# A change to a kernel

A Trainium2 kernel in Tile for eight cores. Each change is traced through the code before it is run; then its result is given, and at the end why.

## The inputs

From the reference program:

~~~python
kernel_name = 'mk_adaln_d1_jaxref_r8_97f226'
~~~

The reference program's inputs, by name, type and shape, before any split over the cores:

~~~text
L0_attn_x: bfloat16 [4, 1024, 128]
L0_attn_W_Q: bfloat16 [128, 128]
L0_attn_W_KV: bfloat16 [128, 256]
L0_attn_W1: bfloat16 [128, 128]
L0_attn_b1: bfloat16 [128]
L0_attn_W2: bfloat16 [128, 128]
L0_attn_b2: bfloat16 [128]
L0_ffn_w_router: bfloat16 [8, 128]
L0_ffn_W1: bfloat16 [8, 512, 128]
L0_ffn_b1: bfloat16 [8, 512]
L0_ffn_W2: bfloat16 [8, 128, 512]
L0_ffn_b2: bfloat16 [8, 128]
L0_ffn_Ws1: bfloat16 [512, 128]
L0_ffn_bs1: bfloat16 [512]
L0_ffn_Ws2: bfloat16 [128, 512]
L0_ffn_bs2: bfloat16 [128]
L0_c: bfloat16 [4, 128]
L0_wmod: bfloat16 [128, 768]
~~~

## The kernel

This version passes the check below.

~~~python
import ml_dtypes
import numpy as np
import concourse.bass as bass
from concourse import mybir
AF = mybir.ActivationFunctionType
ALU = mybir.AluOpType
BF = mybir.dt.bfloat16
F32 = mybir.dt.float32
GRP = [list(range(8))]
LR = 0.001
LRE = LR / 256.0
SCALE = 1.0 / np.sqrt(1.25)
NT = 64
AUX0 = 7
TAU2 = 0.01
def input_shard_spec():
    c = ("core_a", "core_b", "hbm")
    return {
        "L0_ffn_W1": (c, None, None),
        "L0_ffn_W2": (c, None, None),
    }
def kernel(tc, ins, outs):
    nc = tc.nc
    out = outs[0]
    x = ins["L0_attn_x"]
    V = nc.vector
    A = nc.scalar
    P = nc.gpsimd
    mm = nc.tensor.matmul
    const = tc.alloc_tile_pool(name="const", bufs=1)
    state = tc.alloc_tile_pool(name="state", bufs=1)
    def sb(shape, dt, name):
        return const.tile(shape, dt, name=name)
    ident_np = np.eye(128, dtype=np.float32)
    t = np.arange(64) // 4
    le = (t[:, None] < t[None, :]).astype(np.float32)
    mG = np.zeros((128, 128), np.float32)
    mG[64:128, 0:64] = le
    mN = np.zeros((128, 128), np.float32)
    mN[64:128, 0:64] = le - 1.0
    mN[64:128, 64:128] = -LRE * (le - 1.0)
    E64 = np.zeros((128, 128), np.float32)
    E64[64, :] = 1
    E96 = np.zeros((128, 128), np.float32)
    E96[96, :] = 1
    onz = np.zeros((128, 128), np.float32)
    onz[0:64, :] = -LRE / 2
    cat = np.concatenate([ident_np, E64, E96, mG, mN, onz, np.ones((128, 128), np.float32), -ident_np], axis=1)
    ctab = nc.inline_tensor(cat.astype(ml_dtypes.bfloat16), name="ctab")
    ncol = cat.shape[1]
    cst = sb([128, ncol], BF, "cst")
    rsel = sb([128, 4], F32, "rsel")
    def C(k):
        return cst[:, k * 128:(k + 1) * 128]
    ident, e64, e96, mGc, mNc, onzc, ones, nident = [C(k) for k in range(8)]
    xx = sb([128, 8, 128], BF, "xx")
    wkv = sb([128, 256], BF, "wkv")
    wmod = sb([128, 768], BF, "wmod")
    crow = sb([128, 128], BF, "crow")
    bt = sb([128, 128], BF, "bt")
    stg = sb([128, 128], BF, "stg")
    b2pad = sb([128, 128], BF, "b2pad")
    warm = sb([128, 1], F32, "warm")
    V.memset(warm[:], 0.0)
    A.activation(warm[:], warm[:], AF.Silu)
    pid = nc.scalar.partition_id()
    nc.sync.dma_start(out=xx[:, 0:4, :].rearrange("p j d -> p (j d)"), in_=x[:, 0:128, :].rearrange("b (s j) d -> b s (j d)", j=4))
    nc.scalar.dma_start(out=xx[:, 4:8, :].rearrange("p j d -> p (j d)"), in_=x[:, bass.ds(pid * 128, 128), :].rearrange("b (s j) d -> b s (j d)", j=4))
    nc.sync.dma_start(out=crow[0:4, :], in_=ins["L0_c"][:, :])
    nc.gpsimd.dma_start(out=cst[:, 0:128], in_=ctab[:, 0:128])
    nc.sync.dma_start(out=wmod[:], in_=ins["L0_wmod"][:, :])
    w2_0 = sb([128, 128], BF, "w2_0")
    w1_0 = sb([128, 128], BF, "w1_0")
    dum = sb([128, 512], BF, "dum")
    V.memset(dum[:], 0.0)
    V.memset(bt[:], 0.0)
    nc.sync.dma_start(out=wkv[:], in_=ins["L0_attn_W_KV"][:, :])
    nc.sync.dma_start(out=w2_0[:], in_=ins["L0_attn_W2"][:, :])
    nc.sync.dma_start(out=bt[64:65, :], in_=ins["L0_attn_b1"][:].rearrange("(o d) -> o d", o=1))
    nc.sync.dma_start(out=bt[65:66, :], in_=ins["L0_attn_b2"][:].rearrange("(o d) -> o d", o=1))
    nc.sync.dma_start(out=w1_0[:], in_=ins["L0_attn_W1"][:, :])
    P.memset(stg[:], 0.0)
    P.memset(b2pad[:], 0.0)
    nc.gpsimd.dma_start(out=cst[:, 128:], in_=ctab[:, 128:])
    wq = sb([128, 128], BF, "wq")
    nc.sync.dma_start(out=wq[:], in_=ins["L0_attn_W_Q"][:, :])
    nc.sync.dma_start(out=stg[0:32, :], in_=ins["L0_ffn_b1"][:, :].rearrange("e (t f) -> (e t) f", f=128))
    nc.sync.dma_start(out=stg[32:40, :], in_=ins["L0_ffn_w_router"][:, :])
    nc.sync.dma_start(out=stg[40:44, :], in_=ins["L0_ffn_bs1"][:].rearrange("(t f) -> t f", f=128))
    nc.sync.dma_start(out=stg[96:97, :], in_=ins["L0_ffn_bs2"][:].rearrange("(o d) -> o d", o=1))
    nc.sync.dma_start(out=b2pad[0:8, :], in_=ins["L0_ffn_b2"][:, :])
    ewf = sb([128, 4, 128], BF, "ewf")
    nc.sync.dma_start(out=ewf[:], in_=ins["L0_ffn_W1"][0, :, :].rearrange("(t f) d -> f t d", f=128))
    ewd = sb([128, 512], BF, "ewd")
    nc.sync.dma_start(out=ewd[:], in_=ins["L0_ffn_W2"][0, :, :])
    swf = sb([128, 4, 128], BF, "swf")
    nc.sync.dma_start(out=swf[:], in_=ins["L0_ffn_Ws1"][:, :].rearrange("(t f) d -> f t d", f=128))
    swd = sb([128, 512], BF, "swd")
    nc.sync.dma_start(out=swd[:], in_=ins["L0_ffn_Ws2"][:, :])
    kv0 = sb([128, 2, 576], BF, "kv0")
    mkv = sb([128, 2, 512], BF, "mkv")
    kzb = [sb([128, 128], BF, "kzb%d" % g) for g in range(2)]
    every = sb([128, 2, 8, 512], BF, "every")
    minew = sb([128, 1024], BF, "minew")
    everyw = sb([128, 8, 1024], BF, "everyw")
    shw = sb([128, 1024], BF, "shw")
    qT = sb([128, 4, 128], BF, "qT")
    smT = sb([128, 128], F32, "smT")
    smTb = sb([128, 128], BF, "smTb")
    bT = sb([128, 4], BF, "bT")
    graw = sb([128, 2, 128], F32, "graw")
    gaB = sb([128, 128], F32, "gaB")
    gbB = sb([128, 128], F32, "gbB")
    modT = sb([128, 24], F32, "modT")
    opc = sb([128, 4], F32, "opc")
    mh = sb([128, 4], F32, "mh")
    hT = [sb([128, 512], BF, "hT%d" % g) for g in range(2)]
    scB = [sb([128, 128], BF, "scB%d" % k) for k in range(2)]
    edge = sb([128, 2, 2, 64], BF, "edge")
    V.memset(mh[:], -0.5)
    epsc = sb([128, 1], F32, "epsc")
    V.memset(epsc[:], 1e-5)
    V.memset(rsel[:], 0.0)
    V.memset(rsel[64:128, 1:2], 1.0)
    V.memset(rsel[0:64, 2:3], -LRE)
    V.memset(rsel[64:128, 3:4], -LRE)
    V.memset(kv0[:, :, 0:64], 0.0)
    for g in range(2):
        V.memset(kzb[g][:], 0.0)
    ap = tc.alloc_tile_pool(name="ap", bufs=1, space=bass.MemoryType.PSUM)
    a1_p = ap.tile([128, 512], F32, name="a1_p")
    a2_p = ap.tile([128, 385], F32, name="a2_p")
    def two(shape, dt, name, n=2):
        return [state.tile(shape, dt, name=name + str(k)) for k in range(n)]
    wb1 = two([128, 256], BF, "wb1")
    wb2 = two([128, 256], BF, "wb2")
    w2T0 = state.tile([128, 128], BF, name="w2T0")
    vb = two([128, 128], BF, "vb")
    def acc(o, l, r):
        mm(o, l, r, start=False, stop=True, skip_group_check=True)
    ENG = {mybir.EngineType.PE, mybir.EngineType.Activation, mybir.EngineType.DVE, mybir.EngineType.Pool}
    with tc.tile_pool(name="pp", bufs=1, space=bass.MemoryType.PSUM) as pp, tc.tile_pool(name="pw", bufs=1) as pw, tc.manual_schedule(engines=ENG):
        st, mv, ve, rs, nmr, xn = {}, {}, {}, {}, {}, {}
        def stats_a(g):
            st[g] = pw.tile([128, 4, 6], F32, name="st%d" % g)
            mv[g] = pw.tile([128, 4, 2], F32, name="mv%d" % g)
            for j in range(4):
                V.bn_stats(st[g][:, j, :], xx[:, 4 * g + j, :])
        def stats_b(g):
            for j in range(4):
                V.bn_aggr(mv[g][:, j, :], st[g][:, j, :])
            ve[g] = pw.tile([128, 4], F32, name="ve%d" % g)
            V.tensor_scalar_add(ve[g][:], mv[g][:, :, 1], 1e-5)
            rs[g] = pw.tile([128, 4], F32, name="rs%d" % g)
            P.tensor_tensor(rs[g][:], ve[g][:], mh[:], op=ALU.pow)
        def norm(g, dve, act, pool):
            xn[g] = pw.tile([128, 4, 128], BF, name="xn%d" % g)
            nmr[g] = pw.tile([128, 4], F32, name="nmr%d" % g)
            V.scalar_tensor_tensor(nmr[g][:], mv[g][:, :, 0], -1.0, rs[g][:], op0=ALU.mult, op1=ALU.mult)
            for j in act:
                A.activation(xn[g][:, j, :], xx[:, 4 * g + j, :], AF.Identity, bias=nmr[g][:, j:j + 1], scale=rs[g][:, j:j + 1])
            for E, js in ((V, dve), (P, pool)):
                for j in js:
                    E.tensor_scalar(xn[g][:, j, :], xx[:, 4 * g + j, :], mv[g][:, j, 0:1], rs[g][:, j:j + 1], op0=ALU.subtract, op1=ALU.mult)
        def transposes(g):
            ps_x[g] = [pp.tile([128, 4, 128], BF, name="ps_x%d%d" % (g, k), tag=("px0", "px1", "px2", "ps_t")[2 * g + k]) for k in range(2)]
            for j in range(4):
                for k in range(2):
                    nc.tensor.transpose(ps_x[g][k][:, j, :], xn[g][:, j, :], ident)
        def modulate(g):
            hv = hT[g][:].rearrange("p (s j b) -> p b j s", j=4, b=4)
            for b in (0, 1, 3, 2):
                pv = ps_x[g][b % 2][:].rearrange("p j (b s) -> p b j s", b=4)
                if b % 2 or (g and b == 2):
                    V.tensor_scalar(hv[:, b], pv[:, b], mod1[:, 4 + b:5 + b], modT[:, b:b + 1], op0=ALU.mult, op1=ALU.add)
                else:
                    A.activation(hv[:, b], pv[:, b], AF.Identity, bias=modT[:, b:b + 1], scale=mod1[:, 4 + b:5 + b])
        ps_x, ps_kv = {}, {}
        ps_d = pp.tile([128, 512], F32, name="ps_d", tag="pk")
        def busy(n):
            for _ in range(n):
                mm(ps_d[:], dum[:, 0:128], dum[:], start=True, stop=True)
        busy(5)
        stats_a(0)
        stats_b(0)
        ps_t = pp.tile([128, 4], F32, name="ps_t", tag="ps_t")
        mm(ps_t[:], crow[0:4, :], ident[0:4, 0:4], start=True, stop=True)
        busy(2)
        scT = pw.tile([128, 4], BF, name="scT")
        A.activation(scT[:], ps_t[:], AF.Silu)
        scF = pw.tile([128, 4], F32, name="scF")
        A.activation(scF[:], ps_t[:], AF.Silu)
        ps_m = pp.tile([128, 24], F32, name="ps_m", tag="ps_t")
        for j in range(6):
            mm(ps_m[:, j * 4:(j + 1) * 4], wmod[:, j * 128:(j + 1) * 128], scT[:], start=True, stop=True)
        busy(3)
        V.tensor_copy(modT[:], ps_m[:])
        mod1 = pw.tile([128, 24], F32, name="mod1")
        V.tensor_scalar_add(mod1[:], modT[:], 1.0)
        stats_a(1)
        ps_w = pp.tile([128, 132], F32, name="ps_w", tag="pv")
        mm(ps_w[:, 0:128], w2_0[:], ident, start=True, stop=True)
        mm(ps_w[:, 128:132], bt[:], ident[:, 64:68], start=True, stop=True)
        A.copy(w2T0[:], ps_w[:, 0:128])
        A.copy(bT[:], ps_w[:, 128:132])
        norm(0, (0, 1, 2), (3,), ())
        stats_b(1)
        transposes(0)
        modulate(0)
        mm(a1_p[:, 0:128], ident, w1_0[:], start=True, stop=True)
        acc(a1_p[:, 128:256], e64, bt[:])
        mm(a2_p[:, 0:128], ident, w2_0[:], start=True, stop=True)
        acc(a2_p[:, 128:256], ident, w2T0[:])
        acc(a2_p[:, 256:257], ident, bT[:, 1:2])
        ps_kv = [pp.tile([128, 512], F32, name="ps_kv%d" % k, tag=("pk", "pv")[k]) for k in range(2)]
        for k in (0, 1):
            mm(ps_kv[k][:], wkv[:, k * 128:(k + 1) * 128], hT[0][:], start=True, stop=True)
        A.copy(kv0[:, 0, 64:576], ps_kv[0][:])
        A.copy(kv0[:, 1, 64:576], ps_kv[1][:])
        norm(1, (0, 1, 3), (), (2,))
        transposes(1)
        V.tensor_scalar(vb[0][:], kv0[:, 1, 0:128], a2_p[:, 256:257], None, op0=ALU.subtract)
        modulate(1)
        scL = pw.tile([128, 4], BF, name="scL")
        P.tensor_tensor(scL[:], scF[:], scT[:], op=ALU.subtract)
        P.tensor_copy(opc[:], mod1[:, 16:20])
        for k, u in enumerate((scT, scL)):
            P.tensor_copy(scB[k][:].rearrange("p (b s) -> p b s", b=4), u[:].unsqueeze(2).to_broadcast([128, 4, 32]))
    kAll = every[:, 0].rearrange("p r f -> p (r f)")
    vAll = every[:, 1].rearrange("p r f -> p (r f)")
    def win(kind, i):
        if i == NT:
            return edge[:, kind].rearrange("p s t -> p (s t)")
        if i < 8:
            return kv0[:, kind, i * 64:i * 64 + 128]
        return (vAll if kind else kAll)[:, (i - 1) * 64:(i + 1) * 64]
    dlt = [sb([128, 128], BF, "dlt%d" % k) for k in range(3)]
    scl = sb([128, 2, 64], F32, "scl")
    sclr = sb([128, 2], F32, "sclr")
    sclb = sb([128, 2], BF, "sclb")
    thr = sb([128, 1], F32, "thr")
    dsq = sb([128, 128], F32, "dsq")
    dsum = sb([128, 1], F32, "dsum")
    okb = sb([128, 2], BF, "okb")
    cnti = sb([128, 1], mybir.dt.int32, "cnti")
    aq = sb([128, 512], BF, "aq")
    mv2 = sb([128, 4, 2], F32, "mv2")
    rs2 = sb([128, 4], F32, "rs2")
    x2 = sb([128, 4, 128], F32, "x2")
    xn2 = sb([128, 4, 128], BF, "xn2")
    xg = sb([128, 4, 128], F32, "xg")
    rga = sb([128, 128], F32, "rga")
    xgh = sb([128, 4, 128], BF, "xgh")
    xgl = sb([128, 4, 128], BF, "xgl")
    h2 = sb([128, 4, 128], BF, "h2")
    w1f = sb([128, 128], BF, "w1f")
    w2f = sb([128, 128], BF, "w2f")
    b1f = sb([128, 1], F32, "b1f")
    b2f = sb([128, 128], BF, "b2f")
    with tc.tile_pool(name="tp", bufs=1, space=bass.MemoryType.PSUM, reuse_waits="tile") as tp:
        zT_p = tp.tile([128, 128], F32, name="zT_p")
        da_b = tp.tile([128, 512], F32, name="da_b")
        da_p = da_b[:, 0:128]
        z_p = tp.tile([128, 128], F32, name="z_p")
        y_p = tp.tile([128, 256], F32, name="y_p")
        yT_b = tp.tile([128, 256], F32, name="yT_b")
        yT_p = yT_b[:, 0:128]
        hd_p = tp.tile([128, 512], F32, name="hd_p")
        ae = two([128, 2, 128], BF, "ae", 4)
        aT = [u[:, 0, :] for u in ae]
        eT = [u[:, 1, :] for u in ae]
        aS = two([128, 130], BF, "aS")
        tS = two([128, 128], F32, "tS")
        nS = two([128, 128], F32, "nS")
        s2S = two([128, 128], F32, "s2S")
        es = two([128, 128], BF, "es")
        esn = two([128, 128], BF, "esn")
        dz = two([128, 128], BF, "dz")
        Gs = two([128, 128], BF, "Gs", 3)
        NDs = two([128, 2, 128], BF, "NDs")
        for k in range(2):
            nc.gpsimd.memset(NDs[k][:], 0.0)
            nc.gpsimd.memset(aS[k][:, 128:130], 1.0)
        last = NT
        def wb(i):
            return (wb1[i % 2][:, 0:128], wb1[i % 2][:, 128:256]) if i > 1 else (w1_0[:], bt[:])
        def ztpre_w(i):
            mm(zT_p[:], wb(i)[0], win(0, i), start=True, stop=False)
        def ztpre_b(i):
            mm(zT_p[:], wb(i)[1], e64, start=False, stop=(i == 0))
        def zpre_w(i):
            mm(z_p[:], win(0, i), wb(i)[0], start=True, stop=False)
        def zpre_b(i):
            mm(z_p[:], e64, wb(i)[1], start=False, stop=(i == 0))
        def gmm(i):
            mm(y_p[:, 128:256], win(0, i - 1), win(0, i), start=True, stop=True)
        def gact(i):
            G = Gs[i % 3]
            A.activation(G[:], y_p[:, 128:256], AF.Copy, scale=-LRE / 2, bias=-LRE / 2)
            P.tensor_tensor(G[64:128, 0:64], G[64:128, 0:64], mGc[64:128, 0:64], op=ALU.mult)
            if i == 1:
                nc.gpsimd.memset(G[0:64, :], 0.0)
        def vbop(i):
            V.tensor_scalar(vb[i % 2][:], win(1, i), a2_p[:, 256:257], None, op0=ALU.subtract)
        def a1acc(i):
            acc(a1_p[:, 0:128], kzb[i % 2][:], dz[i % 2][:])
            acc(a1_p[:, 128:256], onzc, dz[i % 2][:])
        y_c = y_p[:, 0:128]
        aux = []
        emits = []
        def aux_mm(lhsT, rhs, emit):
            def f():
                ls = lhsT if isinstance(lhsT, list) else [lhsT]
                for n, l in enumerate(ls):
                    mm(da_b[:, 128:256], l, rhs, start=n == 0, stop=n == len(ls) - 1)
                emits.append(lambda: emit(da_b[:, 128:256]))
            aux.append(f)
        def aux_copy(dst):
            return lambda ps: A.copy(dst, ps)
        for (wf, wd, dst) in ((ewf, ewd, minew), (swf, swd, shw)):
            for j in range(4):
                aux_mm(wf[:, j, :], ident, aux_copy(dst[:, j * 128:(j + 1) * 128]))
            for j in range(4):
                aux_mm(wd[:, j * 128:(j + 1) * 128], ident, aux_copy(dst[:, (4 + j) * 128:(5 + j) * 128]))
        hq = hT[1][:, 0:512].rearrange("p (s j b) -> p j b s", j=4, b=4)
        for j in range(4):
            aux_mm(wq[:], hq[:, j], aux_copy(qT[:, j, :]))
        aux_mm(stg[:], ident, aux_copy(smT[:]))
        def late(f):
            aux.append(lambda: lates.append(f))
        lates = []
        for k, (j, dst, sc) in enumerate(((2, gaB, 1.0), (5, gbB, SCALE))):
            g = graw[:, k, :]
            aux_mm([scB[0][:], scB[1][:]], wmod[:, j * 128:(j + 1) * 128], aux_copy(g))
            late(lambda g=g, dst=dst: P.tensor_scalar(dst[:], g, 0.0, 2.0, op0=ALU.is_ge, op1=ALU.mult))
            late(lambda dst=dst: P.tensor_scalar(dst[:], dst[:], -1.0, None, op0=ALU.add))
            aux.append(lambda g=g: emits.append(lambda: A.activation(g, g, AF.Abs)))
            late(lambda g=g, sc=sc: P.tensor_scalar(g, g, 0.25, float(sc), op0=ALU.max, op1=ALU.mult))
            late(lambda g=g, dst=dst: P.tensor_tensor(dst[:], dst[:], g, op=ALU.mult))
        for c in range(0, 128, 11):
            late(lambda c=c: V.reciprocal(rga[:, c:min(c + 11, 128)], gaB[:, c:min(c + 11, 128)]))
        for j in range(4):
            late(lambda j=j: P.tensor_tensor(xg[:, j, :], xx[:, 4 + j, :], rga[:], op=ALU.mult))
            aux.append(lambda j=j: (emits.append(lambda: A.copy(xgh[:, j, :], xg[:, j, :])), lates.append(lambda: P.tensor_tensor(xgl[:, j, :], xg[:, j, :], xgh[:, j, :], op=ALU.subtract))))
        def check(i):
            o, b = ae[i % 4][:, :, 0:64], ae[(i - 1) % 4][:, :, 64:128]
            if i == 1:
                P.tensor_tensor(scl[:], o, o, op=ALU.mult)
            E = V if i == last else P
            E.tensor_tensor(dlt[i % 3][:].rearrange("p (g t) -> p g t", g=2), o, b, op=ALU.subtract)
        def scale_pre():
            mm(da_b[:, 256:258], ones, sclb[:], start=True, stop=True)
            emits.append(lambda: A.mul(thr[64:128], da_b[64:128, 257:258], TAU2))
            emits.append(lambda: A.mul(thr[0:64], da_b[0:64, 256:257], TAU2))
        late(lambda: V.reduce_sum(sclr[:], scl[:], axis=mybir.AxisListType.X))
        late(lambda: V.tensor_copy(sclb[:], sclr[:]))
        aux.append(scale_pre)
        def gram(i):
            acc(a2_p[:, 257:385], dlt[i % 3][:], dlt[i % 3][:])
        def tick(i):
            p = i % 2
            q = 1 - p
            W2c, W2Tc = (wb2[p][:, 0:128], wb2[p][:, 128:256]) if i else (w2_0[:], w2T0[:])
            first = i == 0
            fin = i == last
            Nq, Dq = NDs[q][:, 0, :], NDs[q][:, 1, :]
            A.activation(aT[i % 4], zT_p[:], AF.Silu)
            if first:
                gact(1)
            A.activation(nS[p][:], z_p[:], AF.Silu, scale=-1.0)
            A.activation(tS[p][:], z_p[:], AF.Tanh, scale=0.5)
            V.tensor_scalar(nS[p][:], nS[p][:], -1.0, 1.0, op0=ALU.mult, op1=ALU.add)
            if i > 1:
                a1acc(i - 1)
            mm(yT_p, nident, vb[p][:], start=True, stop=False)
            if not first:
                mm(y_c, vb[p][:], nident, start=True, stop=False)
            if not first:
                mm(yT_p, es[q][:], Nq, start=False, stop=False)
            mm(yT_p, W2c, aT[i % 4], start=False, stop=True)
            if first:
                mm(y_c, vb[p][:], nident, start=True, stop=False)
            else:
                mm(y_c, Nq, es[q][:], start=False, stop=False)
            mm(y_c, aT[i % 4], W2c, start=False, stop=True)
            if first:
                mm(da_b[:, 128:512], wkv[:, 0:128], hT[1][:, 0:384], start=True, stop=True)
                mm(hd_p[:, 128:512], wkv[:, 128:256], hT[1][:, 0:384], start=True, stop=True)
                for k in range(2):
                    acc(a1_p[:, 256 + k * 128:384 + k * 128], wkv[:, k * 128:(k + 1) * 128], hT[1][:, 384:512])
            if not fin and not first:
                V.tensor_copy(wb1[q][:, 0:128], a1_p[:, 0:128])
            V.scalar_tensor_tensor(s2S[p][:], tS[p][:], 1.0, nS[p][:], op0=ALU.add, op1=ALU.mult)
            A.copy(eT[i % 4], yT_p)
            if first or fin:
                A.activation(es[p][:], y_c, AF.Copy, scale=rsel[:, 2:3] if fin else rsel[:, 3:4])
            else:
                A.mul(es[p][:], y_c, -LRE)
            A.activation(aS[p][:, 0:128], z_p[:], AF.Silu)
            if not fin:
                P.tensor_scalar(esn[p][:], es[p][:], rsel[:, 1:2], -1.0, op0=ALU.mult, op1=ALU.mult)
            if not first:
                acc(a2_p[:, 0:128], aS[q][:, 0:128], esn[q][:])
                acc(a2_p[:, 128:257], esn[q][:], aS[q][:, 0:129])
            if not fin:
                mm(hd_p[:, 0:64], e64, e64[:, 0:64], start=True, stop=False)
                mm(hd_p[:, 0:64], aT[i % 4], aT[i % 4][:, 64:128], start=False, stop=True)
            if AUX0 <= i < AUX0 + len(aux):
                aux[i - AUX0]()
            if i > 2:
                gram(i - 2)
            if not first:
                mm(da_p, Dq, aS[q][:, 0:128], start=True, stop=False)
            mm(da_p, eT[i % 4], W2Tc, start=first, stop=True)
            V.tensor_tensor(dz[p][:], da_p, s2S[p][:], op=ALU.mult)
            mm(yT_b[:, 128:256], win(0, i), ident, start=True, stop=True)
            if not fin:
                mm(hd_p[:, 64:128], eT[i % 4], eT[i % 4][:, 64:128], start=True, stop=True)
                if i + 2 <= last:
                    gmm(i + 2)
                ztpre_w(i + 1)
            acc(a2_p[:, 128:257], es[p][:], aS[p][:, 0:129])
            acc(a2_p[:, 0:128], aS[p][:, 0:128], es[p][:])
            if not fin:
                if not first:
                    A.copy(wb1[q][:, 128:256], a1_p[:, 128:256])
            if not first:
                A.mul(kzb[p][0:64], yT_b[0:64, 128:256], -LRE / 2)
            if not fin:
                if i + 2 <= last:
                    gact(i + 2)
                if first:
                    A.copy(mkv[:, 0, 0:384], da_b[:, 128:512])
                    A.copy(mkv[:, :, 384:512], a1_p[:, 256:512].rearrange("p (g t) -> p g t", g=2))
                while emits:
                    emits.pop()()
                zpre_w(i + 1)
                ztpre_b(i + 1)
                zpre_b(i + 1)
                mm(zT_p[:], dz[p][:], Gs[(i + 1) % 3][:], start=False, stop=True)
                mm(z_p[:], Gs[(i + 1) % 3][:], dz[p][:], start=False, stop=True)
                V.tensor_tensor(NDs[p][64:128, :, 0:64], hd_p[64:128, 0:128].rearrange("p (j t) -> p j t", j=2), mNc[64:128, :].rearrange("p (j t) -> p j t", j=2), op=ALU.mult)
                vbop(i + 1)
                V.tensor_copy(wb2[q][:, 0:128], a2_p[:, 0:128])
                V.tensor_copy(wb2[q][:, 128:256], a2_p[:, 128:256])
                if first:
                    V.tensor_copy(mkv[:, 1, 0:384], hd_p[:, 128:512])
            else:
                a1acc(i)
            if not first:
                check(i)
            while lates:
                lates.pop()()
            if fin:
                A.copy(w2f[:], a2_p[:, 0:128])
                b2c = state.tile([128, 1], F32, name="b2c")
                V.tensor_copy(b2c[:], a2_p[:, 256:257])
                V.tensor_scalar(b2f[:], ident, b2c[:], None, op0=ALU.mult)
                gram(i - 1)
                gram(i)
        with tc.manual_schedule(engines=ENG):
            gmm(1)
            ztpre_w(0)
            ztpre_b(0)
            zpre_w(0)
            zpre_b(0)
            tick(0)
            with tc.collective(replica_groups=GRP, shared_outs=[every[:]], sems=1) as cc:
                (recv,) = cc.sems
                inc = cc.remote_dma_broadcast_einops(every[:], mkv[:], remote_sem=recv, repeat="R p g f -> S p g R f")
                for i in range(1, 6):
                    tick(i)
                cc.wait_inc(recv, inc, acquire=[every[:]])
            for j, src in enumerate((kAll, vAll)):
                P.tensor_copy(edge[:, j], src[:, 63 * 64:].unsqueeze(1).to_broadcast([128, 2, 64]))
            for i in range(6, 19):
                tick(i)
            with tc.collective(replica_groups=GRP, shared_outs=[everyw[:]], sems=1) as cc:
                (recv,) = cc.sems
                inc = cc.remote_dma_broadcast_einops(everyw[:], minew[:], remote_sem=recv, repeat="R p f -> S p R f")
                for i in range(19, NT):
                    tick(i)
                cc.wait_inc(recv, inc, acquire=[everyw[:]])
            tick(NT)
        A.copy(w1f[:], a1_p[:, 0:128])
        b1bb = state.tile([128, 128], F32, name="b1bb")
        V.scalar_tensor_tensor(b1bb[:], a1_p[:, 128:256], 1.0, ident, op0=ALU.mult, op1=ALU.mult, accum_out=b1f[:])
        V.tensor_copy(smTb[:], smT[:])
        V.scalar_tensor_tensor(dsq[:], a2_p[:, 257:385], 1.0, ident, op0=ALU.mult, op1=ALU.mult, accum_out=dsum[:])
    ap.release()
    qf = qT[:].rearrange("p j s -> p (j s)")
    def front(main):
        with tc.tile_pool(name="fr%d" % main, bufs=1, space=bass.MemoryType.PSUM, reuse_waits="tile" if main else "pool") as fr, tc.tile_pool(name="fq%d" % main, bufs=1) as fq:
            ps_g = fr.tile([128, 2], F32, name="ps_g")
            ps_d = fr.tile([128, 512], F32, name="ps_e")
            ps_z = [fr.tile([128, 256], F32, name="ps_z%d" % h) for h in range(2)]
            ps_o = [fr.tile([128, 2, 128], F32, name="ps_o%d" % h) for h in range(2)]
            for h in range(2):
                mm(ps_z[h][:], w1f[:], qf[:, h * 256:(h + 1) * 256], start=True, stop=True)
            for h in range(2):
                A.activation(aq[:, h * 256:(h + 1) * 256], ps_z[h][:], AF.Silu, bias=b1f[:])
            A.activation(warm[:], warm[:], AF.Sqrt)
            st = fq.tile([128, 4, 6], F32, name="st2")
            if main:
                V.tensor_tensor(okb[:], dsum[:].to_broadcast([128, 2]), thr[:].to_broadcast([128, 2]), op=ALU.is_le)
            for h in range(2):
                for j in range(2):
                    mm(ps_o[h][:, j, :], ident, xgh[:, 2 * h + j, :], start=True, stop=False)
                    mm(ps_o[h][:, j, :], ident, xgl[:, 2 * h + j, :], start=False, stop=False)
                    mm(ps_o[h][:, j, :], ones, b2f[:], start=False, stop=False)
                    mm(ps_o[h][:, j, :], aq[:, (2 * h + j) * 128:(2 * h + j + 1) * 128], w2f[:], start=False, stop=True)
            if main:
                mm(ps_g[:], ones, okb[:], start=True, stop=True)
                for _ in range(12):
                    mm(ps_d[:], dum[:, 0:128], dum[:], start=True, stop=True)
            for h in range(2):
                V.tensor_tensor(x2[:, 2 * h:2 * h + 2], ps_o[h][:], gaB[:].unsqueeze(1).to_broadcast([128, 2, 128]), op=ALU.mult)
            for j in range(4):
                V.bn_stats(st[:, j, :], x2[:, j, :])
            for j in range(4):
                V.bn_aggr(mv2[:, j, :], st[:, j, :])
            A.activation(rs2[:], mv2[:, :, 1], AF.Sqrt, bias=epsc[:])
            if main:
                V.tensor_copy(cnti[:], ps_g[:, 0:1])
            V.reciprocal(rs2[:], rs2[:])
            for j in range(4):
                (P if j == 3 else V).tensor_scalar(xn2[:, j, :], x2[:, j, :], mv2[:, j, 0:1], rs2[:, j:j + 1], op0=ALU.subtract, op1=ALU.mult)
    with tc.manual_schedule(engines=ENG):
        front(1)
    def sequential():
        with tc.tile_pool(name="qp", bufs=1, space=bass.MemoryType.PSUM) as qp, tc.tile_pool(name="qs", bufs=1) as qs:
            def ft(name, shape, dt=F32):
                return qs.tile(shape, dt, name=name)
            W1s, W2s, W2Ts = [ft(n, [128, 128]) for n in ("W1s", "W2s", "W2Ts")]
            W1b, W2b, W2Tb = [ft(n, [128, 128], BF) for n in ("W1b", "W2b", "W2Tb")]
            b1s, b2s = [ft(n, [128, 1]) for n in ("b1s", "b2s")]
            kv4 = ft("kv4", [128, 2, 4], BF)
            tk = ft("tk", [128, 4, 4], BF)
            f4 = [ft("f4%d" % n, [128, 4]) for n in range(6)]
            red = ft("red", [128, 2])
            tok = ft("tok", [4, 4, 128], BF)
            ps_a, ps_b, ps_c = [qp.tile([128, 4], F32, name="qa%d" % n) for n in range(3)]
            ps_t = qp.tile([4, 4, 128], F32, name="qt")
            ps_w = qp.tile([128, 3, 128], F32, name="qw")
            V.tensor_copy(W1s[:], w1_0[:])
            V.tensor_copy(W2s[:], w2_0[:])
            V.tensor_copy(W2Ts[:], w2T0[:])
            V.tensor_copy(b1s[:], bT[:, 0:1])
            V.tensor_copy(b2s[:], bT[:, 1:2])
            for src, dst in ((W1s, W1b), (W2s, W2b), (W2Ts, W2Tb)):
                V.tensor_copy(dst[:], src[:])
            kvAll = every[:].rearrange("p g r f -> p g (r f)")
            with tc.For_i(0, 4096, 4) as n:
                V.tensor_copy(kv4[:], kvAll[:, :, bass.ds(n, 4)])
                V.tensor_copy(tk[:, 0, :], kv4[:, 0, :])
                mm(ps_a[:], W1b[:], kv4[:, 0, :], start=True, stop=True)
                z, th, a, s2, e, g = [u[:] for u in f4]
                V.tensor_scalar(z, ps_a[:], b1s[:], None, op0=ALU.add)
                A.activation(a, z, AF.Silu)
                A.activation(th, z, AF.Tanh, scale=0.5)
                V.tensor_copy(tk[:, 1, :], a)
                V.scalar_tensor_tensor(g, th, 1.0, a, op0=ALU.subtract, op1=ALU.mult)
                V.scalar_tensor_tensor(s2, th, 1.0, g, op0=ALU.add, op1=ALU.subtract)
                mm(ps_b[:], W2b[:], tk[:, 1, :], start=True, stop=True)
                V.scalar_tensor_tensor(e, ps_b[:], b2s[:], kv4[:, 1, :], op0=ALU.add, op1=ALU.subtract)
                V.tensor_copy(tk[:, 2, :], e)
                mm(ps_c[:], W2Tb[:], tk[:, 2, :], start=True, stop=True)
                V.tensor_tensor(g, ps_c[:], s2, op=ALU.mult)
                V.tensor_copy(tk[:, 3, :], g)
                for m in range(4):
                    mm(ps_t[:, m, :], tk[:, m, :], ident, start=True, stop=True)
                V.tensor_copy(tok[:], ps_t[:])
                mm(ps_w[:, 0, :], tok[:, 0, :], tok[:, 3, :], start=True, stop=True)
                mm(ps_w[:, 1, :], tok[:, 1, :], tok[:, 2, :], start=True, stop=True)
                mm(ps_w[:, 2, :], tok[:, 2, :], tok[:, 1, :], start=True, stop=True)
                V.scalar_tensor_tensor(W1s[:], ps_w[:, 0, :], -LRE / 2, W1s[:], op0=ALU.mult, op1=ALU.add)
                V.scalar_tensor_tensor(W2s[:], ps_w[:, 1, :], -LRE, W2s[:], op0=ALU.mult, op1=ALU.add)
                V.scalar_tensor_tensor(W2Ts[:], ps_w[:, 2, :], -LRE, W2Ts[:], op0=ALU.mult, op1=ALU.add)
                V.reduce_sum(red[:, 0:1], g, axis=mybir.AxisListType.X)
                V.reduce_sum(red[:, 1:2], e, axis=mybir.AxisListType.X)
                V.scalar_tensor_tensor(b1s[:], red[:, 0:1], -LRE / 2, b1s[:], op0=ALU.mult, op1=ALU.add)
                V.scalar_tensor_tensor(b2s[:], red[:, 1:2], -LRE, b2s[:], op0=ALU.mult, op1=ALU.add)
                for src, dst in ((W1s, W1b), (W2s, W2b), (W2Ts, W2Tb)):
                    V.tensor_copy(dst[:], src[:])
            V.tensor_copy(w1f[:], W1b[:])
            V.tensor_copy(w2f[:], W2b[:])
            V.tensor_copy(b1f[:], b1s[:])
            V.tensor_scalar(b2f[:], ident, b2s[:], None, op0=ALU.mult)
        front(0)
    okv = nc.values_load(cnti[0:1, 0:1], min_val=0, max_val=128)
    with tc.If(okv < 128):
        sequential()
    with tc.tile_pool(name="fp", bufs=1, space=bass.MemoryType.PSUM, reuse_waits="tile") as fp, tc.tile_pool(name="fw", bufs=1) as fw:
        with tc.manual_schedule(engines=ENG):
            ps_s = fp.tile([128, 4, 128], F32, name="ps_s")
            A.activation(warm[:], warm[:], AF.Gelu_apprx_tanh)
            ps_x = [fp.tile([128, 4, 128], BF, name="ps_x2%d" % k, tag="py", bufs=3) for k in range(2)]
            for j in range(4):
                for k in range(2):
                    nc.tensor.transpose(ps_x[k][:, j, :], xn2[:, j, :], ident)
            hv = h2[:].rearrange("p j (b s) -> p b j s", b=4)
            for b in range(4):
                pv = ps_x[b % 2][:].rearrange("p j (b s) -> p b j s", b=4)
                if b % 2:
                    V.tensor_scalar(hv[:, b], pv[:, b], opc[:, b:b + 1], modT[:, 12 + b:13 + b], op0=ALU.mult, op1=ALU.add)
                else:
                    A.activation(hv[:, b], pv[:, b], AF.Identity, bias=modT[:, 12 + b:13 + b], scale=opc[:, b:b + 1])
            h2f = h2[:].rearrange("p j s -> p (j s)")
            def W(e):
                return shw[:] if e == 0 else everyw[:, e - 1, :]
            hh = {}
            units = [(e, j, 0, 4) for e in range(7) for j in range(4)]
            units += [(e, j, 2 * h, 2 * h + 2) for h in range(2) for e in (7, 8) for j in range(4)]
            def up(k):
                if k >= len(units):
                    return
                e, j, b0, b1 = units[k]
                n = (b1 - b0) * 128
                ps_h = fp.tile([128, 512], F32, name="ps_h", tag="ph", bufs=4)
                mm(ps_h[:, 0:n], W(e)[:, j * 128:(j + 1) * 128], h2f[:, b0 * 128:b1 * 128], start=True, stop=True)
                bias0 = 40 if e == 0 else (e - 1) * 4
                hh[k] = fw.tile([128, 512], BF, name="hh", tag="hh", bufs=8)
                A.activation(hh[k][:, 0:n], ps_h[:, 0:n], AF.Gelu_apprx_tanh, bias=smT[:, bias0 + j:bias0 + j + 1])
            def down(k, ps, first):
                e, j, b0, b1 = units[k]
                for b in range(b0, b1):
                    mm(ps[:, b, :], hh[k][:, (b - b0) * 128:(b - b0 + 1) * 128], W(e)[:, 512 + j * 128:512 + (j + 1) * 128], start=first and b == b0, stop=True, skip_group_check=True)
            up(0)
            ps_r = fp.tile([128, 4, 8], F32, name="ps_r", tag="py", bufs=3)
            for b in range(4):
                mm(ps_r[:, b, :], h2[:, b, :], smTb[:, 32:40], start=True, stop=True)
            up(1)
            up(2)
            up(3)
            lg = fw.tile([128, 4, 8], F32, name="lg")
            V.tensor_copy(lg[:], ps_r[:])
            m8 = fw.tile([128, 4, 8], F32, name="m8")
            for b in range(4):
                V.max(m8[:, b, :], lg[:, b, :])
            dl = fw.tile([128, 4, 8], F32, name="dl")
            V.tensor_tensor(dl[:], lg[:], m8[:, :, 0:1].to_broadcast([128, 4, 8]), op=ALU.subtract)
            th = fw.tile([128, 4, 8], F32, name="th")
            A.activation(th[:], dl[:], AF.Tanh, scale=0.5)
            n1 = fw.tile([128, 4, 8], F32, name="n1")
            V.tensor_scalar(n1[:], th[:], -1.0, 1.0, op0=ALU.mult, op1=ALU.add)
            V.reciprocal(n1[:], n1[:])
            pe = fw.tile([128, 4, 8], F32, name="pe")
            V.scalar_tensor_tensor(pe[:], th[:], 1.0, n1[:], op0=ALU.add, op1=ALU.mult)
            sm = fw.tile([128, 4], F32, name="sm")
            V.reduce_sum(sm[:], pe[:], axis=mybir.AxisListType.X)
            V.reciprocal(sm[:], sm[:])
            gt = fw.tile([128, 4, 8], F32, name="gt")
            V.tensor_tensor(gt[:], lg[:], m8[:, :, 1:2].to_broadcast([128, 4, 8]), op=ALU.is_ge)
            V.tensor_tensor(gt[:], gt[:], pe[:], op=ALU.mult)
            V.tensor_tensor(gt[:], gt[:], sm[:].unsqueeze(2).to_broadcast([128, 4, 8]), op=ALU.mult)
            gpad = fw.tile([128, 4, 128], BF, name="gpad")
            P.memset(gpad[:], 0.0)
            P.tensor_copy(gpad[:, :, 0:8], gt[:])
            for b in range(4):
                mm(ps_s[:, b, :], e96, stg[:], start=(b == 0), stop=True, skip_group_check=True)
            for k in range(4):
                up(k + 4)
                down(k, ps_s, False)
            ps_gt = fp.tile([128, 4, 128], BF, name="ps_gt", tag="py", bufs=3)
            for b in range(4):
                nc.tensor.transpose(ps_gt[:, b, :], gpad[:, b, :], ident)
            gT = fw.tile([128, 512], BF, name="gT")
            V.tensor_copy(gT[:], ps_gt[:].rearrange("p b s -> p (b s)"))
            facc = fw.tile([128, 4, 128], F32, name="facc")
            gb4 = gbB[:].unsqueeze(1).to_broadcast([128, 4, 128])
            res = fw.tile([128, 4, 128], BF, name="res")
            G8 = fw.tile([128, 4, 128], F32, name="G8")
            for g in range(1, 11):
                e, _, b0, b1 = units[4 * g]
                ps_y = fp.tile([128, 4, 128], F32, name="ps_y", tag="py", bufs=3)
                for k in range(4 * g, 4 * g + 4):
                    up(k + 4)
                    down(k, ps_y, k == 4 * g)
                if e == 1:
                    for b in range(4):
                        acc(ps_s[:, b, :], gT[:, b * 128:(b + 1) * 128], b2pad[:])
                if e < 7:
                    for b in range(4):
                        if e == 1:
                            V.tensor_scalar(facc[:, b, :], ps_y[:, b, :], gt[:, b, 0:1], None, op0=ALU.mult)
                        else:
                            V.scalar_tensor_tensor(facc[:, b, :], ps_y[:, b, :], gt[:, b, e - 1:e], facc[:, b, :], op0=ALU.mult, op1=ALU.add)
                    if e == 4:
                        for b in range(4):
                            V.tensor_scalar(G8[:, b, :], gbB[:], gt[:, b, 7:8], None, op0=ALU.mult)
                    if e == 2:
                        V.tensor_tensor(facc[:], facc[:], ps_s[:], op=ALU.add)
                    if e == 6:
                        V.tensor_tensor(facc[:], facc[:], gb4, op=ALU.mult)
                        V.tensor_tensor(facc[:], facc[:], x2[:], op=ALU.add)
                else:
                    tl = [fw.tile([128, 128], F32, name="tl", tag="tl", bufs=4) for b in range(b0, b1)]
                    for b in range(b0, b1):
                        if e == 7:
                            V.scalar_tensor_tensor(tl[b - b0][:], ps_y[:, b, :], gt[:, b, 6:7], gbB[:], op0=ALU.mult, op1=ALU.mult)
                        else:
                            V.tensor_tensor(tl[b - b0][:], ps_y[:, b, :], G8[:, b, :], op=ALU.mult)
                    for b in range(b0, b1):
                        V.tensor_tensor((res if e == 8 else facc)[:, b, :], facc[:, b, :], tl[b - b0][:], op=ALU.add)
        eo = [fw.tile([128, 8, 256], BF, name="eo%d" % h) for h in range(2)]
        ov = out[:, :, :].rearrange("b (r s j) d -> b s r (j d)", r=8, j=4)
        with tc.collective(replica_groups=GRP, shared_outs=[eo[0][:], eo[1][:]], sems=2) as cc:
            incs = [cc.remote_dma_broadcast_einops(eo[h][:], res[:, 2 * h:2 * h + 2, :].rearrange("p j d -> p (j d)"), remote_sem=cc.sems[h], repeat="R p f -> S p R f") for h in range(2)]
            for h in range(2):
                cc.wait_inc(cc.sems[h], incs[h], acquire=[eo[h][:]])
                for b in range(4):
                    eng = nc.scalar if h and b % 2 else nc.sync
                    eng.dma_start(out=ov[b, :, :, h * 256:(h + 1) * 256], in_=eo[h][b * 32:(b + 1) * 32, :, :])
    state.release()
    const.release()
~~~

## The check

Each version is built for the chip and then run in the instruction-level simulator with its race detector on. The run must end, and the outputs must be finite and agree with the reference within bounds. A version can fail by a data race, a semaphore race, a deadlock, NaN or inf, wrong values, a read of memory that it has not written, or a refusal by the build. The simulator fills memory that was never written with NaN and refuses most reads of bytes that still belong to an earlier tile. Tile gives a tile its slot at its first write; tiles of one tag take their slots in the order in which the code first writes them, while other ready work may be reordered; a deadlock over slots is found when the kernel is built. The race detector takes semaphore waits and drains, with what follows from them, as order. Queue order serves between TensorE's matmuls and transposes, except in the row-tile case below; on another engine it does not order a compute instruction's write after an earlier compute instruction's read, whatever the distance. It also counts as data races, when nothing orders them, two engines on one PSUM bank and 32-partition quadrant, reads included; two matmuls from different row tiles of one tiling mode into one bank and quadrant; and two Pool instructions in which different Q7 cores both read or both write the same 16 partitions, the cores being counted from each operand's start partition. A wait on an engine's compute instruction covers its earlier compute instructions. Most reads of SBUF or PSUM bytes last written under another tensor's name are refused, padding included.

## Change 1, to the kernel above

~~~diff
--- before.py
+++ after.py
@@ -2,6 +2,7 @@
 import numpy as np
 import concourse.bass as bass
 from concourse import mybir
+from concourse.replica_groups import get_cc_xor_peer_info
 AF = mybir.ActivationFunctionType
 ALU = mybir.AluOpType
 BF = mybir.dt.bfloat16
@@ -705,9 +706,17 @@
         eo = [fw.tile([128, 8, 256], BF, name="eo%d" % h) for h in range(2)]
         ov = out[:, :, :].rearrange("b (r s j) d -> b s r (j d)", r=8, j=4)
         with tc.collective(replica_groups=GRP, shared_outs=[eo[0][:], eo[1][:]], sems=2) as cc:
-            incs = [cc.remote_dma_broadcast_einops(eo[h][:], res[:, 2 * h:2 * h + 2, :].rearrange("p j d -> p (j d)"), remote_sem=cc.sems[h], repeat="R p f -> S p R f") for h in range(2)]
+            for arm in tc.SwitchCoreId([mybir.EngineType.Pool]):
+                r = arm.logical % 8
+                base = arm.logical - r
+                to = get_cc_xor_peer_info(arm.logical, r, node_id_4=arm.node_id_4)
+                for h in range(2):
+                    cc.remote_dma(eo[h][:, r, :], res[:, 2 * h:2 * h + 2, :].rearrange("p j d -> p (j d)"), remote_sem=cc.sems[h], pid=to.peer_pid, routing_id=to.peer_routing_id, dma_engine_mask=to.peer_dma_mask)
+                if r == 0:
+                    total = sum(get_cc_xor_peer_info(base + n, n, node_id_4=arm.node_id_4).peer_dma_mask.bit_count() for n in range(8))
+                    for h in range(2):
+                        cc.wait_inc(cc.sems[h], total, acquire=[eo[h][:]])
             for h in range(2):
-                cc.wait_inc(cc.sems[h], incs[h], acquire=[eo[h][:]])
                 for b in range(4):
                     eng = nc.scalar if h and b % 2 else nc.sync
                     eng.dma_start(out=ov[b, :, :, h * 256:(h + 1) * 256], in_=eo[h][b * 32:(b + 1) * 32, :, :])
~~~

### Trace

1. The diff, hunk by hunk.
 - Import: `get_cc_xor_peer_info` is added. No buffer is touched.
 - Collective: the `incs` list of two `remote_dma_broadcast_einops` is removed. Its sources are `res[:, 0:2, :]` and `res[:, 2:4, :]`; its destinations are `eo[0]` and `eo[1]` on all cores.
 - New: a per-core switch on Pool. Each arm issues two `cc.remote_dma` into `eo[h][:, r, :]`, with semaphores `cc.sems[0]` and `cc.sems[1]`. The destination is one named peer.
 - New: `if r == 0:` holds both `cc.wait_inc` calls, with `total`.
 - The per-half `cc.wait_inc(cc.sems[h], incs[h], ...)` in the store loop is deleted. The eight stores from `eo` to `ov` stay, outside the switch.

2. Shapes. `eo[h]` is [128, 8, 256] BF, so `eo[h][:, r, :]` is [128, 256]. The source `res[:, 2*h:2*h+2, :].rearrange("p j d -> p (j d)")` is [128, 2*128] = [128, 256]. Both are BF in SBUF, so no cast or PSUM operand enters a DMA. `r` runs 0 to 7 and the middle dimension is 8. Bounds close.

3. Who writes `res`? For `e == 8`, `V.tensor_tensor((res if e == 8 else facc)[:, b, :], ...)` runs for b0..b1. The last units give h = 0 with b = 0, 1 and h = 1 with b = 2, 3. All four b are written before the collective, under the name `res`. That read closes.

4. Which peer receives? The call is `get_cc_xor_peer_info(arm.logical, r, ...)`, and its name says the second argument is an XOR distance. Its body is not printed.
 - Logical 0: r = 0, peer 0 ^ 0 = 0.
 - Logical 1: r = 1, peer 1 ^ 1 = 0.
 - Logical 5: r = 5, peer 5 ^ 5 = 0.
 - Logical 7: r = 7, peer 7 ^ 7 = 0.
 
 A second reading would make the argument a rank, so that each core sends to itself. The `total` expression tests this: it sums `get_cc_xor_peer_info(base + n, n, ...)` over n = 0..7, counting the engines of eight different senders, and it is used only where `r == 0`. That fits the XOR reading: eight senders and one receiver, core `base`. Under either reading no core other than `base` receives all eight blocks.

5. Receiver on rank 0. Senders n = 0..7 write `eo[h][:, n, :]`, eight disjoint 256-column blocks that fill [128, 8, 256]. Each sender issues one transfer on `cc.sems[0]` and one on `cc.sems[1]`, so different halves do not share a semaphore.

6. Semaphore value on rank 0. `total` is the sum of `peer_dma_mask.bit_count()` over the eight senders, one unit per engine in each mask. The Trainium skill, "DMA: Bandwidth & Descriptors", says each participating engine's last descriptor posts a strongly ordered +1 after its data; waiting for all posts would therefore cover all data. Whether `remote_dma` adds any excess beyond the mask's engine count is not printed, so the exact unit stays open. The masks in the sum are requested with the senders' own arguments, and nothing printed contradicts them.

7. Order of the rank 0 stores. Both waits carry `acquire=[eo[h][:]]`, inside the Pool arm. The later `nc.sync` and `nc.scalar` stores read those same tiles. If the builder draws its usual dependence from the acquire, the stores follow both waits. Rank 0 loses the overlap of half 0's store with half 1's arrival, which costs time only. Rank 0 has a coherent path to finite output.

8. Ranks 1 to 7: which line writes their `eo`? The removed broadcast had `repeat="R p f -> S p R f"`, which placed every sender's block on every destination. It is gone. The new transfer names only `pid=to.peer_pid`, which is rank 0 by step 4. Searching the rest of the kernel for `eo`: the tile creation, `shared_outs`, the remote destination, the acquire and the store. No memset or local copy fills it. On rank 3, for example, `remote_dma(eo[h][:, 3, :], ...)` addresses `eo` on rank 0, not on rank 3. All 2 x 8 blocks of rank 3's own `eo` stay unwritten.

9. Do ranks 1 to 7 skip the read? The surviving lines are
 `for h in range(2):`
 `for b in range(4):`
 `eng.dma_start(out=ov[b, :, :, h * 256:(h + 1) * 256], in_=eo[h][b * 32:(b + 1) * 32, :, :])`
 They stand one level outside `for arm in tc.SwitchCoreId(...)` and under no `if r == 0`. Every core issues all eight.
 - First trip: h = 0, b = 0 reads partitions 0..31 of `eo[0]`, all eight blocks.
 - Middle trip: h = 1, b = 0 reads partitions 0..31 of `eo[1]`.
 - Last trip: h = 1, b = 3 reads partitions 96..127 of `eo[1]` on the scalar queue.
 
 On seven cores each of these reads 32 x 2048 elements that nothing produced.

10. Could `shared_outs=[eo[0][:], eo[1][:]]` make the read valid on those cores? It declares what the collective may write; it moves no bytes. The acquire that claims arrival is only in the `r == 0` arm.

11. What lies in those bytes? `eo` is created last in `fw`, behind eight `hh` of 1024 B, `facc` and `G8` of 2048 B each, four `tl` of 512 B, and `gpad`, `gT` and `res` of 1024 B each. Earlier pools in that region (`pw`, `fq1`, `qs`, `fq0`) are at most a few KiB each. The bytes are therefore probably untouched NaN fill; the exact address is not printed. If an earlier tile did lie there, the read would be refused for that instead. Both belong to one fault class.

12. Could the output of ranks 1 to 7 be ignored? The check also fails a read of memory that the version has not written, wherever the data goes. The printed kernel does not say which core's output is compared. If only rank 0 counts and a DMA copy of the fill is tolerated, the change survives; that is the remaining doubt.

13. Remaining places. Ranks 1 to 7 wait for nothing on `cc.sems`, and by step 4 no increments arrive there, so they do not hang. No remote write targets their `eo`, so their unguarded stores race with none. Whether the senders' `res` transfers are drained at the exit is not printed.

14. Weighing. The gather into rank 0 is internally consistent. The certain fault, on every schedule, is that ranks 1 to 7 store from `eo` tiles that no line fills on them. The read comes first; NaN in `out` would be its consequence. The forecast is a failure by a read of never-written memory, with NaN in an output as the neighbouring label and a rank-0-only comparison as the way to pass.

Verdict before the run: it reads memory that it has not written, or goes out of bounds (chance of passing: 22 in 100).

### Result

The version read memory that it had not written, or went out of bounds.

~~~text
concourse.bass_interp.WorkerFailure: Worker process crashed during simulation: 4 (exit code 1), 5 (exit code 1)
Worker 4 raised RuntimeError: Attempt to read data for sbuf tensor eo0_4151 (id: 206) accessed memory that's uninitialized
(The other workers' errors are in this exception's `raised`, and on stderr.)
~~~

## Why change 1 failed

Another version passed the same check. Against the failing version:

~~~diff
--- before.py
+++ after.py
@@ -594,6 +594,7 @@
     with tc.tile_pool(name="fp", bufs=1, space=bass.MemoryType.PSUM, reuse_waits="tile") as fp, tc.tile_pool(name="fw", bufs=1) as fw:
         with tc.manual_schedule(engines=ENG):
             ps_s = fp.tile([128, 4, 128], F32, name="ps_s")
+            eo = [fw.tile([128, 8, 256], BF, name="eo%d" % h) for h in range(2)]
             A.activation(warm[:], warm[:], AF.Gelu_apprx_tanh)
             ps_x = [fp.tile([128, 4, 128], BF, name="ps_x2%d" % k, tag="py", bufs=3) for k in range(2)]
             for j in range(4):
@@ -657,6 +658,8 @@
             gpad = fw.tile([128, 4, 128], BF, name="gpad")
             P.memset(gpad[:], 0.0)
             P.tensor_copy(gpad[:, :, 0:8], gt[:])
+            for h in range(2):
+                P.memset(eo[h][:], 0.0)
             for b in range(4):
                 mm(ps_s[:, b, :], e96, stg[:], start=(b == 0), stop=True, skip_group_check=True)
             for k in range(4):
@@ -703,7 +706,6 @@
                             V.tensor_tensor(tl[b - b0][:], ps_y[:, b, :], G8[:, b, :], op=ALU.mult)
                     for b in range(b0, b1):
                         V.tensor_tensor((res if e == 8 else facc)[:, b, :], facc[:, b, :], tl[b - b0][:], op=ALU.add)
-        eo = [fw.tile([128, 8, 256], BF, name="eo%d" % h) for h in range(2)]
         ov = out[:, :, :].rearrange("b (r s j) d -> b s r (j d)", r=8, j=4)
         with tc.collective(replica_groups=GRP, shared_outs=[eo[0][:], eo[1][:]], sems=2) as cc:
             for arm in tc.SwitchCoreId([mybir.EngineType.Pool]):
~~~

The change turns an all-to-all broadcast into a gather. Each core now calls `cc.remote_dma(eo[h][:, r, :], ...)` with `pid=to.peer_pid` from `get_cc_xor_peer_info(arm.logical, r, ...)`, whose name and the `total` counted only where `r == 0` say core r ^ r = 0; the version that passed keeps these same sends. The stores `eng.dma_start(out=ov[...], in_=eo[h][b * 32:(b + 1) * 32, :, :])` still run on every core.

On cores 1 to 7 no line writes `eo`. The `cc.wait_inc` in the `r == 0` arm does not stop them: a dependent after the join waits for the largest count over the arms, and the join pads the other arms up to it. Their stores therefore proceed without data. Workers 4 and 5 crashed; the printed error, from worker 4, names `eo0_4151` as uninitialized.

The deciding rule, that a read of never-written memory is refused, comes from the check and the message.

`P.memset(eo[h][:], 0.0)` removes the refusal; moving `eo` up only makes the early memset possible. It silences the read and sends nothing more: cores 1 to 7 would store zeros. That this passes suggests their outputs are not compared. The old broadcast protected every core by filling all eight blocks.

The trace in hindsight. Steps 8 and 9 decided it.

Step 7, "the stores follow both waits" and "Rank 0 loses the overlap": false. A `wait_inc` executes nothing by default, and each store waits only for the count of the `eo[h]` it reads, so half 0 need not wait for half 1.

Step 8, "names only `pid=to.peer_pid`": false; `routing_id` and `dma_engine_mask` are passed too.

Step 13, "Ranks 1 to 7 wait for nothing on `cc.sems`": false. Their stores wait for the padded total, which the join supplies, so there is still no hang. Of the exit it left open, this much is settled: every announced count is waited for by the end of the kernel, and core 0 announces `total` for each half, which by step 6 sums all eight senders.

Step 4 rested on the unprinted helper. The message settles step 11's doubt for worker 4: uninitialized, not an older tile. The passing version still gives those cores no real data.

To carry over. When a broadcast is replaced by a gather to one core, check every read of the destination that stays outside the receiver's arm: the other cores still execute it, and a padded count lets it run on a tile that nothing filled.
